# A change to a kernel

A Trainium2 kernel in raw Bass. Each change is traced through the code before it is run; then its result is given, and at the end why.

## The inputs

From the reference program:

~~~python
kernel_name = 'mk_vit_tower_d4_tok_img256_r4_57e772'
~~~

The reference program's inputs, by name, type and shape:

~~~text
x: float32 [128, 64, 64, 3]
L0_tok_input_grid: float32 [64, 64, 2]
L0_tok_P_w: float32 [5, 32]
L0_tok_P_b: float32 [32]
L0_tok_spec_wr: float32 [4, 32, 32, 16, 16]
L0_tok_spec_wi: float32 [4, 32, 32, 16, 16]
L0_tok_conv_w: float32 [4, 32, 32, 3, 3]
L0_tok_conv_b: float32 [4, 32]
L0_tok_Q1_w: float32 [32, 32]
L0_tok_Q1_b: float32 [32]
L0_tok_Q2_w: float32 [32, 1]
L0_tok_Q2_b: float32 [1]
L0_attn_Wq: float32 [64, 64]
L0_attn_bq: float32 [64]
L0_attn_Wk: float32 [64, 64]
L0_attn_bk: float32 [64]
L0_attn_Wv: float32 [64, 64]
L0_attn_bv: float32 [64]
L0_attn_Wl: float32 [64, 64]
L0_attn_bl: float32 [64]
L0_attn_gamma: float32 [64]
L0_attn_beta: float32 [64]
L0_ffn_ln1_w: float32 [64]
L0_ffn_ln2_w: float32 [64]
L0_ffn_wq: float32 [64, 64]
L0_ffn_wk: float32 [32, 64]
L0_ffn_wv: float32 [32, 64]
L0_ffn_wo: float32 [64, 64]
L0_ffn_router_w: float32 [8, 64]
L0_ffn_w1: float32 [8, 170, 64]
L0_ffn_w2: float32 [8, 64, 170]
L0_ffn_w3: float32 [8, 170, 64]
L1_attn_ln1_g: float32 [64]
L1_attn_ln1_b: float32 [64]
L1_attn_qkv_w: float32 [64, 192]
L1_attn_qkv_b: float32 [192]
L1_attn_bias_table: float32 [1023]
L1_attn_scale: float32 []
L1_attn_proj_w: float32 [64, 64]
L1_attn_proj_b: float32 [64]
L1_attn_ln2_g: float32 [64]
L1_attn_ln2_b: float32 [64]
L1_ffn_W1: float32 [64, 256]
L1_ffn_b1: float32 [256]
L1_ffn_Wg: float32 [256, 8]
L1_ffn_bg: float32 [8]
L1_ffn_Wd: float32 [8, 256, 64]
L1_ffn_bd: float32 [8, 64]
L2_attn_ln1_g: float32 [64]
L2_attn_ln1_b: float32 [64]
L2_attn_Wx: float32 [64, 256]
L2_attn_bx: float32 [256]
L2_attn_Wq: float32 [32, 4]
L2_attn_Wk: float32 [32, 4]
L2_attn_Wv: float32 [32, 32]
L2_attn_Wo: float32 [256, 64]
L2_attn_bo: float32 [64]
L2_attn_ln2_g: float32 [64]
L2_attn_ln2_b: float32 [64]
L2_attn_W1: float32 [64, 256]
L2_attn_b1: float32 [256]
L2_attn_W2: float32 [256, 64]
L2_attn_b2: float32 [64]
L2_ffn_sW1: float32 [64, 64]
L2_ffn_sb1: float32 [64]
L2_ffn_sW2: float32 [64, 128]
L2_ffn_sb2: float32 [128]
L2_ffn_sW3: float32 [128, 64]
L2_ffn_sb3: float32 [64]
L2_ffn_eW1: float32 [4, 64, 128]
L2_ffn_eb1: float32 [4, 128]
L2_ffn_eW2: float32 [4, 128, 64]
L2_ffn_eb2: float32 [4, 64]
L2_ffn_eW3: float32 [4, 64, 64]
L2_ffn_eb3: float32 [4, 64]
L2_ffn_gW: float32 [64, 4]
L2_ffn_gb: float32 [4]
L3_attn_Wq: float32 [64, 512]
L3_attn_Wk: float32 [64, 512]
L3_attn_Wv: float32 [64, 512]
L3_attn_Wo: float32 [512, 64]
L3_ffn_Wg: float32 [64, 8]
L3_ffn_bg: float32 [8]
L3_ffn_W1: float32 [8, 64, 128]
L3_ffn_b1: float32 [8, 128]
L3_ffn_W2: float32 [8, 128, 64]
L3_ffn_b2: float32 [8, 64]
~~~

## The kernel

This version passes the check below. Parts that the changes do not touch are left out, as marked.

~~~python
import numpy as np
import concourse.bass as bass
from concourse import mybir
from contextlib import ExitStack
F32 = mybir.dt.float32
ACT = mybir.ActivationFunctionType
ALU = mybir.AluOpType
AX = mybir.AxisListType
IMGS, ROWS, COLS, WID, LAYERS = 128, 64, 64, 32, 4
MX, MY = 16, 16
J = ROWS // 2
PIX = J * COLS
MODES = 2 * MX * MY
CH = 512
NCH = PIX // CH
PAIRS = IMGS // 2
KXT = 4
XT = IMGS * 6 // 128
ET = 1 + XT
# ... lines 20 to 25 stand in the diff
    a = np.arange(8)
    cls = [(px, py) for px in range(2) for py in range(2)]
    j, w = np.arange(16).reshape(4, 4), np.arange(32)
    fwd = np.zeros((4, 4, 32, 4, 2, 8, 8))
    inv = np.zeros((4, 8, 8, 2, 16, 32))
    for k, (px, py) in enumerate(cls):
        kx, ky = 2 * a + px, 2 * a + py
# ... lines 33 to 37 left out
    fwd = fwd.transpose(1, 2, 0, 3, 4, 5, 6).reshape(128, 4, 4, 128)
    inv = inv.reshape(4, 128, CH).transpose(1, 0, 2)
    kx = EVEN_FIRST
# ... lines 41 to 53 left out
def build_tokenizer(nc, x_pairs, grid_rows, embed_w, embed_b, spec_uv, conv_w, conv_b, q1_w, q1_b, q2_w, q2_b,
                    fwd_dram, inv_dram, tw_dram, eye_dram, tok, h_dram, g_dram, m_dram):
    with ExitStack() as ctx:
        sb = lambda n, s: ctx.enter_context(nc.sbuf_tensor(n, s, F32))
        pb = lambda n: ctx.enter_context(nc.psum_tensor(n, [128, CH], F32))
        sem = lambda n: ctx.enter_context(nc.semaphore(n))
        arena = sb("arena", [128, 2 * 8192])
# ... lines 61 to 69 stand in the diff
        eye = sb("eye", [128, 128])
        mode_tile = [sb(f"mode_tile{u}", [128, MX // KXT, 2, 64]) for u in range(2)]
        work = sb("work", [128, 9216])
        x_modes = work[:, 0:8192].rearrange("p (n m) -> p n m", m=MX * MY)
# ... lines 74 to 81 left out
        expand_bd = sb("expand_bd", [128, 128])
# ... lines 83 to 91 left out
        uv = [sb(f"uv{u}", [128, 2, MY, WID]) for u in range(2)]
        twid = [sb(f"twid{u}", [128, 8]) for u in range(2)]
# ... lines 94 to 102 left out
        mbank = [zbank[0], zbank[1], tbank[0], tbank[1]]
        xbank = [gbank[0], gbank[1], abank[0], abank[1]]
# ... lines 105 to 110 stand in the diff
        zeroed = sem("tiles_zeroed")
        zeroed_v = sem("borders_zeroed")
# ... lines 113 to 124 stand in the diff
        expand_dve = sem("expanded_copied_dve")
        x_conv_done = sem("x_conv_done")
        x_conv_ready = sem("x_conv_ready")
        rows_loaded = [sem(f"rows_loaded{u}") for u in range(2)]
        modes_loaded = [sem(f"modes_loaded{u}") for u in range(2)]
        z_done = sem("z_done")
# ... lines 131 to 135 left out
        h_new = sem("h_new")
# ... lines 137 to 139 left out
        cols_folded = sem("cols_folded")
        fwd_done = sem("fwd_done")
        g_ready = sem("g_ready")
        h_stored = [sem(f"h_stored{u}") for u in range(2)]
        g_stored = [sem(f"g_stored{u}") for u in range(2)]
# ... lines 145 to 150 left out
        quarter_in = [sem(f"quarter_loaded{u}") for u in range(2)]
        uv_in = [sem(f"uv_loaded{u}") for u in range(2)]
        part_ready = sem("partial_ready")
        mixw_ready = sem("mix_weights_ready")
        mix_done = sem("mix_done")
        mixed_act = sem("mixed_copied_act")
# ... lines 157 to 163 stand in the diff
                body(i)
        def over_layer(eng, body):
            body(0)
            with eng.Fori(1, NP - 1) as i:
                body(i)
            body(NP - 1)
        def over_head(eng, body):
            body(0)
            body(1)
# ... lines 173 to 178 stand in the diff
            return isinstance(n, int) and n == PAIRS - 1
# ... lines 180 to 215 stand in the diff
            sp.wait_ge(zeroed, NZERO)
            if t == 0:
# ... lines 218 to 223 stand in the diff
                nonlocal n
                sp.dma_start(dst, src).then_inc(consts, 16)
                n += 1
            load(inv[:], inv_dram)
            bias = lambda ap: ap.rearrange("(c o) -> c o", o=1)
            row = lambda ap: ap.rearrange("(o c) -> o c", o=1)
            for g in range(4):
# ... lines 231 to 242 stand in the diff
                    load(embed_t[part, at + 12 + k:at + 13 + k], bias(embed_w[k, :]))
                load(embed_t[part, at + 14:at + 15], bias(embed_b))
            for k in range(4):
                part = slice(32 * k, 32 * k + 32)
                load(q1_bias[part, :], bias(q1_b))
                load(q1_bd[part, part], q1_w)
                load(q2_bd[part, k:k + 1], q2_w)
# ... lines 250 to 298 stand in the diff
                    sp.dma_start(conv_bd[32 * (so + dy):32 * (so + dy) + 32, :, 32 * so:32 * so + 32],
                                 conv_w[bass.ds(l, 1), dy, :, :, :].rearrange("l c x o -> (l c) x o"))\
                        .then_inc(conv_in, 16)
            for k in range(4):
                sp.dma_start(conv_bias[32 * k:32 * k + 32, :],
                             conv_b[bass.ds(l, 1), :].rearrange("l (c o) -> (l c) o", o=1)).then_inc(conv_in, 16)
        NCONV = 10
        def sp_store_rows(sp, u, n, before):
            sp.wait_ge(h_new, NCH * (before + n + 1))
            sp.wait_ge(zeroed, NZERO)
            sp.dma_start(h_dram[bass.ds(n, 1), :, :, :, :].rearrange("a g s c n -> (a g s c) n"),
                         rows_out[u]).then_inc(h_stored[u], 16)
        def sp_store_modes(sp, u, n, before):
            sp.wait_ge(g_ready, before + n + 1)
            sp.wait_ge(zeroed, NZERO)
            sp.dma_start(g_dram[:, :, :, :, bass.ds(2 * n, 2), :].rearrange("s c r q a m -> a (s c) (r q) m"),
                         modes_out[u][:].rearrange("p (k m) -> p k m", k=8)).then_inc(g_stored[u], 16)
        def sp_store_tokens(sp, u, n):
            sp.wait_ge(tok_ready, n + 1)
            sp.wait_ge(zeroed, NZERO)
# ... lines 319 to 322 left out
        def sp_stores(sp, u, n, l):
            if warm(n):
                sp_store_modes(sp, u, n - 2, ET + PAIRS * l)
            if not is_first(n):
                sp_store_rows(sp, 1 - u, n - 1, PAIRS * l)
        def sp_last_stores(sp, l):
# ... lines 329 to 344 stand in the diff
                                 m_dram[bass.ds(n, 1), a, :, :].rearrange("x (t p) c -> p (x t) c", p=128))\
                        .then_inc(modes_loaded[u], 16)
            load_modes_of(0, 0)
            def body(i):
                for u in range(2):
                    n = 2 * i + u
                    if warm(n):
# ... lines 352 to 368 stand in the diff
                            sp.wait_ge(zeroed, NZERO)
                        load_modes_of(1 - u, n + 1)
                    if not last:
                        sp_stores(sp, u, n, l)
                    elif warm(n):
                        sp_store_tokens(sp, u, n - 2)
            over_layer(sp, body)
# ... lines 376 to 384 stand in the diff
                sp.wait_ge(mixed_dve, 32 * l + 2 * (kx + 1))
                sp.wait_ge(zeroed, NZERO)
                px, a = kx // 8, kx % 8
# ... lines 388 to 442 stand in the diff
                layer(l, "mid")
            layer(LAYERS - 1, "last")
            for u in range(2):
                sp.wait_ge(tok_stored[u], 64 * NP)
                sp.wait_ge(h_stored[u], 16 * NP * (LAYERS - 1))
                sp.wait_ge(g_stored[u], 16 * NP * (LAYERS - 1))
                sp.wait_ge(m_stored[u], 16 * 8 * LAYERS)
# ... lines 450 to 458 stand in the diff
            nc.gpsimd.memset(q1_bd[:], 0.0).then_inc(zeroed, 1)
            nc.gpsimd.memset(q2_bd[:], 0.0).then_inc(zeroed, 1)
            nc.gpsimd.memset(conv_bd[:], 0.0).then_inc(zeroed, 1)
        def before_layers(kind, l):
            return ET + PAIRS * l, PAIRS * l
        def pe_inverse(pe, u, i, l, k):
            n = 2 * i + u + PAIRS * l
            if k == 0:
                pe.wait_ge(modes_loaded[u], 32 * (i + NP * l + 1))
# ... lines 468 to 473 left out
        def pe_z(pe, u, i, kind, l, o):
            n = 2 * i + u
            before, layers = before_layers(kind, l)
            c, bank = ORDER[o], zbank[o % 2]
            cols = slice(CH * c, CH * c + CH)
            k = NCH * (n + layers) + o
            if not (isinstance(n, int) and NCH * n + o < 2):
# ... lines 481 to 487 stand in the diff
                                            rows[:, :, 0:COLS], start=True, stop=True)
                last.then_inc(z_done, 1)
                return
            if o == 0:
                pe.wait_ge(rows_loaded[u], 48 * (i + NP * (l - 1) + 1))
            grid = lambda ap: ap.rearrange("p (j w) -> p j w", w=COLS)
            out = [grid(bank[64 * a:64 * a + 64, :]) for a in range(2)]
            src = [grid(rows_in[u][:, a, cols]) for a in range(2)]
            for a in range(2):
                nc.tensor.matmul(out[a], conv_bd[:, 1, :], src[a], start=True, stop=False)
            for a in range(2):
                nc.tensor.matmul(out[a][:, :, 1:COLS], conv_bd[:, 0, :], src[a][:, :, 0:COLS - 1], start=False, stop=False)
            for a in range(2):
                last = nc.tensor.matmul(out[a][:, :, 0:COLS - 1], conv_bd[:, 2, :], src[a][:, :, 1:COLS],
                                        start=False, stop=True)
            last.then_inc(z_done, 1)
# ... lines 504 to 526 left out
        def pe_pair(pe, u, i, kind, l):
            n = 2 * i + u
            before, _ = before_layers(kind, l)
            first = isinstance(n, int) and n == 0
            fold = kind != "last"
            late = fold and not first
            following = not is_last(n)
# ... lines 534 to 547 stand in the diff
                next_inverse(1)
                pe_z(pe, u, i, kind, l, 3)
                pe_head(pe, u, n, 3)
                return
# ... lines 552 to 558 stand in the diff
            if late:
                pe_forward(pe, 1 - u, n - 1, before, 1)
            next_inverse(1)
            pe_z(pe, u, i, kind, l, 3)
# ... lines 563 to 567 left out
        def pe_head(pe, u, n, o):
            first = first_step(n, o)
            if first is not None:
# ... lines 571 to 575 left out
                rows = rows_out[u if o >= 2 else 1 - u]
# ... lines 577 to 597 left out
        def _(pe):
            def run(kind, l):
                def body(i):
                    for u in range(2):
# ... lines 602 to 638 stand in the diff
                            pe.wait_ge(mixed_act if y % 2 == 0 else mixed_dve, 32 * l + 2 * kx - 1 + y // 2)
                        for yy in range(4):
# ... lines 641 to 645 left out
                        last.then_inc(mix_done, 1)
# ... lines 647 to 650 left out
            pe.wait_ge(basis_in, 32)
# ... lines 652 to 660 left out
            for dx in range(3):
                last = nc.tensor.matmul(abank[0][32 * dx:32 * dx + 32, 0:64], embed_t[:], conv_bd[:, dx, :],
# ... lines 663 to 669 stand in the diff
                mix_out(l)
# ... lines 671 to 675 left out
        def _(act):
# ... lines 677 to 703 left out
            def pair(u, n, kind, l, i):
# ... lines 705 to 726 left out
            def run(kind, l):
# ... lines 728 to 731 left out
                if kind != "last":
                    turned_copy(PAIRS - 1 + before_layers(kind, l)[0], 1)
# ... lines 734 to 756 stand in the diff
                        for k, (so, r) in enumerate([(0, 0), (0, 1), (1, 0), (1, 1)]):
                            g = 4 * kx + k
                            if g >= 2:
                                act.wait_ge(mixw_ready, 64 * l + g - 1)
# ... lines 761 to 763 left out
                    if kx >= 1:
                        m = kx - 1
                        for y in (0, 2):
                            act.wait_ge(mix_done, 64 * l + 4 * m + y + 1)
                            if m >= 2:
# ... lines 769 to 774 stand in the diff
                if kind == "first":
                    act.wait_ge(x_conv_done, 1)
                    nc.scalar.activation(x_conv[0:96, :], abank[0][0:96, 0:64], ACT.Identity).then_inc(x_conv_ready, 1)
# ... lines 778 to 787 left out
        def _(dve):
# ... lines 789 to 806 left out
            def new_rows(u, n, kind, l, o):
                before, layers = before_layers(kind, l)
                g = n + before
                if o == 0 and (kind != "first" or warm(n)):
# ... lines 811 to 813 left out
                    elif warm(n):
                        dve.wait_ge(q1_done, NCH * (n - 1))
# ... lines 816 to 819 left out
                dve.wait_ge(z_done, k + 1)
# ... lines 821 to 824 left out
                nc.vector.scalar_tensor_tensor(out=out, in0=out, scalar=0.01, in1=out, op0=ALU.mult, op1=ALU.max)\
                    .then_inc(h_new, 1)
            def fold(u, g, q, h):
# ... lines 828 to 834 stand in the diff
                    up, low = (rows_out[u][:, CH * c:CH * c + CH] for c in (ORDER[2 * q], ORDER[2 * q + 1]))
                    out = [by_row[:, x, :] for x in range(2)]
                if not (isinstance(g, int) and g == 0 and q == 0):
                    dve.wait_ge(cols_folded, 2 * g + q)
                nc.vector.tensor_tensor(out[0], up, low, ALU.add)
                nc.vector.tensor_tensor(out[1], up, low, ALU.subtract).then_inc(rows_folded, 1)
# ... lines 841 to 862 left out
            def pair(u, n, kind, l, i):
# ... lines 864 to 922 left out
            def run(kind, l):
# ... lines 924 to 928 left out
                if kind == "last":
                    for o in range(NCH):
                        head(0, PAIRS, o, NP)
# ... lines 932 to 953 stand in the diff
                            dve.wait_ge(mix_done, 64 * l + 4 * (kx - 1))
                        dve.wait_ge(uv_in[v], 48 * (8 * l + kx // 2 + 1))
                        for k, (so, r) in enumerate([(0, 0), (0, 1), (1, 0), (1, 1)]):
                            dve.wait_ge(part_ready, 64 * l + 4 * kx + k + 1)
                            nc.vector.scalar_tensor_tensor(out=mix_w[v][:, :, r, so, :], in0=uv[v][:, 1 - r, :, :],
                                                           scalar=twid[v][:, 4 * so + 2 * r + 1:4 * so + 2 * r + 2],
                                                           in1=partial[k % 2][:], op0=ALU.mult, op1=ALU.add)\
                                .then_inc(mixw_ready, 1)
                    if kx >= 1:
                        m = kx - 1
                        for y in (1, 3):
                            dve.wait_ge(mix_done, 64 * l + 4 * m + y + 1)
# ... lines 966 to 978 stand in the diff
                if t >= 1:
# ... lines 980 to 982 left out
            dve.wait_ge(consts, 16 * NCONSTS)
# ... lines 984 to 1015 left out
    c["before"] = np.tile((e[None, :] < e[:, None]).astype(np.float32).reshape(1, 64), (128, 1))
# ... lines 1017 to 1026 left out
def block_weights(i):
    w = {}
    col = lambda v: np.asarray(v).reshape(-1, 1)
    row = lambda v: np.broadcast_to(np.asarray(v).reshape(1, -1), (128, np.asarray(v).size))
# ... lines 1031 to 1118 left out
def packed(parts):
    total = sum(np.asarray(v).shape[1] for v in parts.values())
    out, at, where = np.zeros((128, total), np.float32), 0, {}
# ... lines 1122 to 1195 left out
    def sem(self, stage, who):
        return self.sems[stage, who]
# ... lines 1198 to 1201 left out
    def __init__(self, signals, who, eng, stage, it, apart=False):
        self.s, self.who, self.eng, self.stage, self.it, self.apart = signals, who, eng, stage, it, apart
# ... lines 1204 to 1211 left out
def build_blocks(nc, tok, out_dram, weights_dram, consts_dram, where_w, where_c):
    with ExitStack() as ctx:
        sb = lambda n, s: ctx.enter_context(nc.sbuf_tensor(n, s, F32))
        sem = lambda n: ctx.enter_context(nc.semaphore(n))
        wts = sb("weights", [128, weights_dram.shape[1]])
        cst = sb("constants", [128, consts_dram.shape[1]])
        def W(name):
            src, where = (wts, where_w) if name in where_w else (cst, where_c)
            p, at, n = where[name]
# ... lines 1221 to 1235 left out
        banks = [ctx.enter_context(nc.psum_tensor(f"banks{u}", [128, 4, 512], F32)) for u in R]
# ... lines 1237 to 1243 left out
        eye = W("eye")
# ... lines 1245 to 1257 left out
        def moments_vector(d, tag, src, first=None):
# ... lines 1259 to 1281 left out
        def ln_vector(d, tag, src, dst, first=None):
# ... lines 1283 to 1315 left out
        def flip_tensor(p, tag, src, after, bank=0):
# ... lines 1317 to 1332 left out
        at = lambda t: 128 * (2 * (t % 2) + t // 2)
# ... lines 1334 to 1515 left out
        def l0f_tensor(p):
# ... lines 1517 to 1533 left out
            for u in R:
                p.need("act", "v", u)
                p.need("dve", "k", u)
                for b in range(BATCHES):
                    o = slice(64 * (b % 2), 64 * (b % 2) + 64)
                    for g in range(4):
                        rows = slice(32 * g, 32 * g + 16)
# ... lines 1541 to 1584 left out
            for j in range(NTILE + 1):
                if j < NTILE:
                    cols = slice(128 * j, 128 * j + 128)
# ... lines 1588 to 1718 left out
        def small_softmax(d, src, n, after, exp_step, at=96, who="pe", by_half=lambda ap: ap):
# ... lines 1720 to 1738 left out
        def small_exp(a, n, step, at=96):
# ... lines 1740 to 1784 left out
        def weigh_vector(d, t, bank, weight, n, after, bias=None):
# ... lines 1786 to 2376 left out
    scratch = lambda name, shape: nc.dram_tensor(name, shape, F32, kind="Internal").ap()
# ... lines 2378 to 2387 left out
~~~

## The check

Each version is built for the chip and then run in the instruction-level simulator with its race detector on. The run must end, and the outputs must be finite and agree with the reference within bounds. A version can fail by a data race, a semaphore race, a deadlock, NaN or inf, wrong values, a read of memory that it has not written, or a refusal by the build. The simulator fills memory that was never written with NaN and refuses most reads of bytes that still belong to an earlier tile.

## Change 1, to the kernel above

~~~diff
--- before.py
+++ after.py
@@ -20,6 +20,7 @@
 PITCH = COLS + 1
 PLANE = (J + 2) * PITCH + 1
 SPAN = (J - 1) * PITCH + COLS
+RUN = J * PITCH + 1
 ORDER = (0, 2, 1, 3)
 EVEN_FIRST = np.concatenate([np.arange(0, 16, 2), np.arange(1, 16, 2)])
 def tokenizer_constants():
@@ -61,9 +62,9 @@
         modes_q = [arena[:, 8192 * u:8192 * u + 8192].rearrange("p (n m) -> p n m", n=IMGS) for u in range(2)]
         rows_in = [arena[:, 4096 * u:4096 * u + 4096].rearrange("p (a n) -> p a n", a=2) for u in range(2)]
         rows_out = [arena[:, 8448 + 2048 * u:8448 + 2048 * u + 2048] for u in range(2)]
-        planes = [arena[:, 2304 * u:2304 * u + PLANE] for u in range(2)]
-        inner = [arena[:, 2304 * u + PITCH + 1:2304 * u + PITCH + 1 + J * PITCH]
-                 .rearrange("p (j w) -> p j w", w=PITCH)[:, :, 0:COLS] for u in range(2)]
+        planes = [arena[:, 2304 * t:2304 * t + PLANE] for t in range(ET)]
+        inner = [arena[:, 2304 * t + PITCH + 1:2304 * t + PITCH + 1 + J * PITCH]
+                 .rearrange("p (j w) -> p j w", w=PITCH)[:, :, 0:COLS] for t in range(ET)]
         x_rows = [arena[:, 4160 * u:4160 * u + 4160].rearrange("p (a n) -> p a n", a=2) for u in range(2)]
         fwd = sb("fwd_basis", [128, 4, 4, 128])
         inv = sb("inv_basis", [128, 4, CH])
@@ -105,6 +106,8 @@
         scratch = lambda name, shape: nc.dram_tensor(name, shape, F32, kind="Internal").ap()
         x_pad = scratch("x_pad", (PAIRS, 2, 2, 3, PLANE))
         grid_pad = scratch("grid_pad", (2, 3, PLANE))
+        x_slots = scratch("x_slots", (IMGS, 4, 3, RUN))
+        grid_slots = scratch("grid_slots", (4, 3, RUN))
         x_spec = scratch("x_spec", (IMGS, 6, 2, MX * MY))
         grid_spec = scratch("grid_spec", (6, 2, MX * MY))
         consts = sem("consts_loaded")
@@ -113,12 +116,12 @@
         conv_in = sem("conv_weights_loaded")
         q_ready = sem("q_bias_scaled")
         basis_in = sem("basis_loaded")
-        x_in = [sem(f"x_loaded{u}") for u in range(2)]
-        grid_in = sem("grid_loaded")
-        pad_stored = [sem(f"planes_stored{u}") for u in range(2)]
+        tile_in = [sem(f"tile_loaded{t}") for t in range(ET)]
+        pad_stored = sem("planes_stored")
+        slots_stored = sem("slots_stored")
         x_stored = [sem(f"x_modes_stored{u}") for u in range(2)]
         x_modes_in = sem("x_modes_loaded")
-        grid_rows_in = sem("grid_rows_loaded")
+        grid_rows_in = [sem(f"grid_rows_loaded{u}") for u in range(2)]
         x_rows_in = [sem(f"x_rows_loaded{u}") for u in range(2)]
         expanded = sem("modes_expanded")
         expand_act = sem("expanded_copied_act")
@@ -157,7 +160,7 @@
         mixed_dve = sem("mixed_copied_dve")
         m_stored = [sem(f"m_stored{u}") for u in range(2)]
         NP = PAIRS // 2
-        NZERO = 9
+        NZERO = 6 + ET + 1
         def over_pairs(eng, body):
             body(0)
             with eng.Fori(1, NP) as i:
@@ -173,6 +176,8 @@
             with eng.Fori(2, NP - 1) as i:
                 body(i)
             body(NP - 1)
+        def expand_banks(q, i):
+            return xbank if q >= 2 or i % 2 == 0 else mbank
         def is_first(n):
             return isinstance(n, int) and n == 0
         def is_last(n):
@@ -180,36 +185,8 @@
         def warm(n):
             return not (isinstance(n, int) and n < 2)
         x_flat = x_pairs.rearrange("n p x -> (n p) x")
-        pad_flat = x_pad.rearrange("n a s c x -> (n a s c) x")
         spec_flat = x_spec.rearrange("g p r m -> (g p) (r m)")
         tile_buffer = lambda t: (t + 1) % 2
-        def sp_load_tile(sp, t):
-            u = tile_buffer(t)
-            if t == 0:
-                for s in range(2):
-                    sp.dma_start(inner[u][3 * s:3 * s + 2, :, :],
-                                 grid_rows[2 * s:2 * s + 2, :].rearrange("p (j w) -> p j w", w=COLS)).then_inc(grid_in, 16)
-                return
-            if t >= 2:
-                sp.wait_ge(pad_stored[u], 16 * (t // 2))
-                sp.wait_ge(zeroed, NZERO)
-                sp.wait_ge(cols_folded, 2 * (t - 1))
-                sp.wait_ge(zeroed, NZERO)
-            sp.dma_start(inner[u], x_flat[128 * (t - 1):128 * t, :].rearrange("p (j w) -> p j w", w=COLS))\
-                .then_inc(x_in[u], 16)
-        def tile_loaded(eng, t):
-            if t == 0:
-                eng.wait_ge(grid_in, 32)
-            else:
-                eng.wait_ge(x_in[tile_buffer(t)], 16 * ((t + 1) // 2) if t % 2 else 16 * (t // 2))
-        def sp_store_plane(sp, t):
-            u = tile_buffer(t)
-            tile_loaded(sp, t)
-            sp.wait_ge(zeroed, NZERO)
-            if t == 0:
-                sp.dma_start(grid_pad.rearrange("s k x -> (s k) x"), planes[u][0:6, :]).then_inc(pad_stored[u], 16)
-            else:
-                sp.dma_start(pad_flat[128 * (t - 1):128 * t, :], planes[u]).then_inc(pad_stored[u], 16)
         def sp_store_spectrum(sp, t):
             u = tile_buffer(t)
             sp.wait_ge(g_ready, t + 1)
@@ -218,6 +195,36 @@
                 sp.dma_start(grid_spec.rearrange("p r m -> p (r m)"), modes_out[u][0:6, :]).then_inc(x_stored[u], 16)
             else:
                 sp.dma_start(spec_flat[128 * (t - 1):128 * t, :], modes_out[u][:]).then_inc(x_stored[u], 16)
+        pad_flat = x_pad.rearrange("n a s c x -> (n a s c) x")
+        def sp_embed_loads(sp):
+            sp.wait_ge(zeroed, 2)
+            for s in range(2):
+                sp.dma_start(inner[0][3 * s:3 * s + 2, :, :],
+                             grid_rows[2 * s:2 * s + 2, :].rearrange("p (j w) -> p j w", w=COLS)).then_inc(tile_in[0], 16)
+            sp.dma_start(eye[:], eye_dram).then_inc(basis_in, 16)
+            for t in range(1, ET):
+                sp.wait_ge(zeroed, 2 + t)
+                sp.dma_start(inner[t], x_flat[128 * (t - 1):128 * t, :].rearrange("p (j w) -> p j w", w=COLS))\
+                    .then_inc(tile_in[t], 16)
+                if t == 1:
+                    sp.dma_start(fwd[:], fwd_dram).then_inc(basis_in, 16)
+        def tile_loaded(eng, t):
+            eng.wait_ge(tile_in[t], 32 if t == 0 else 16)
+        def sp_store_plane(sp, t):
+            tile_loaded(sp, t)
+            sp.wait_ge(zeroed, NZERO)
+            if t == 0:
+                sp.dma_start(grid_pad.rearrange("s k x -> (s k) x"), planes[t][0:6, :]).then_inc(pad_stored, 16)
+            else:
+                sp.dma_start(pad_flat[128 * (t - 1):128 * t, :], planes[t]).then_inc(pad_stored, 16)
+        def sp_slot(sp, slot):
+            start, rows = ROW_START[slot], ROW_SET[slot]
+            sp.wait_ge(pad_stored, 16 * ET)
+            sp.dma_start(x_slots[:, slot, :, :],
+                         x_pad[:, :, rows, :, start:start + RUN].rearrange("n a c x -> (n a) c x")).then_inc(slots_stored, 16)
+            sp.dma_start(grid_slots[slot, :, :], grid_pad[rows, :, start:start + RUN]).then_inc(slots_stored, 16)
+        ROW_SET = (1, 0, 1, 0)
+        ROW_START = (0, PITCH, PITCH, 2 * PITCH)
         def sp_constants(sp):
             n = 0
             def load(dst, src):
@@ -231,12 +238,12 @@
                 for ri in range(2):
                     for s in range(2):
                         cols = slice(64 * s + 32 * ri, 64 * s + 32 * ri + 32)
-                        at = 32 * g + 6 * ri + 3 * s
-                        load(expand_bd[at:at + 3, cols], embed_w[2:5, :])
-                        load(expand_bd[at + 12:at + 14, cols], embed_w[0:2, :])
-                        load(expand_bd[at + 14:at + 15, cols], row(embed_b))
+                        at = 32 * g + 6 * s + ri
+                        load(expand_bd[at:at + 5:2, cols], embed_w[2:5, :])
+                        load(expand_bd[at + 12:at + 15:2, cols], embed_w[0:2, :])
+                        load(expand_bd[at + 16:at + 17, cols], row(embed_b))
             for r in range(4):
-                part, at = slice(32 * r, 32 * r + 32), 3 * SLOT[r]
+                part, at = slice(32 * r, 32 * r + 32), 3 * r
                 for k in range(3):
                     load(embed_t[part, at + k:at + k + 1], bias(embed_w[2 + k, :]))
                 for k in range(2):
@@ -250,49 +257,36 @@
             load(q2_bias[:], q2_b.rearrange("(o c) -> o c", o=1).broadcast_to([128, 1]))
             assert n == NCONSTS, n
         NCONSTS = 1 + 48 + 24 + 12 + 1
-        SLOT = (0, 2, 1, 3)
-        ROW_SET = (1, 1, 0, 0)
-        ROW_START = (0, PITCH, PITCH, 2 * PITCH)
-        def sp_embed(sp):
-            sp.dma_start(fwd[:], fwd_dram).then_inc(basis_in, 16)
-            sp.dma_start(eye[:], eye_dram).then_inc(basis_in, 16)
-            sp.wait_ge(zeroed, 3)
-            sp_load_tile(sp, 1)
-            sp_load_tile(sp, 0)
-            sp.wait_ge(zeroed, NZERO)
-            sp_constants(sp)
+        def sp_embed_stores(sp):
             for t in range(ET):
                 sp_store_plane(sp, t)
-                if t >= 1:
-                    sp_store_spectrum(sp, t - 1)
-                if t + 2 < ET:
-                    sp_load_tile(sp, t + 2)
-            sp_store_spectrum(sp, ET - 1)
+                sp_store_spectrum(sp, t)
             for u in range(2):
                 sp.wait_ge(x_stored[u], 16 * ((ET + u) // 2))
-                sp.wait_ge(pad_stored[u], 16 * ((ET + u) // 2))
             for g in range(4):
-                for ri in range(2):
-                    at = 32 * g + 6 * ri
-                    sp.dma_start(x_modes[at:at + 6, :, :], x_spec[32 * g:32 * g + 32, :, ri, :].rearrange("g p m -> p g m"))\
-                        .then_inc(x_modes_in, 16)
-                    sp.dma_start(x_modes[at + 12:at + 18, :, :],
-                                 grid_spec[:, ri, :].unsqueeze(1).broadcast_to([6, 32, MX * MY])).then_inc(x_modes_in, 16)
-        def sp_grid_rows(sp):
-            sp.wait_ge(mix_done, 64)
-            for u in range(2):
-                for dx in range(3):
-                    for slot in range(4):
-                        at, start = 32 * dx + 12 + 3 * slot, ROW_START[slot] + dx
-                        plane = grid_pad[ROW_SET[slot], :, start:start + SPAN].unsqueeze(1).broadcast_to([3, 2, SPAN])
-                        sp.dma_start(x_rows[u][at:at + 3, :, 0:SPAN], plane).then_inc(grid_rows_in, 16)
+                at = 32 * g
+                sp.dma_start(x_modes[at:at + 12, :, :], x_spec[32 * g:32 * g + 32, :, :, :].rearrange("g p r m -> (p r) g m"))\
+                    .then_inc(x_modes_in, 16)
+                sp.dma_start(x_modes[at + 12:at + 24, :, :],
+                             grid_spec.rearrange("p r m -> (p r) m").unsqueeze(1).broadcast_to([12, 32, MX * MY]))\
+                    .then_inc(x_modes_in, 16)
+        def sp_grid_rows(sp, u):
+            for dx in range(3):
+                at = 32 * dx + 12
+                sp.dma_start(x_rows[u][at:at + 12, :, 0:SPAN],
+                             grid_slots.rearrange("r k x -> (r k) x")[:, dx:dx + SPAN].unsqueeze(1).broadcast_to([12, 2, SPAN])).then_inc(grid_rows_in[u], 16)
         def sp_x_rows(sp, u, n):
             for dx in range(3):
-                for slot in range(4):
-                    at, start = 32 * dx + 3 * slot, ROW_START[slot] + dx
-                    sp.dma_start(x_rows[u][at:at + 3, :, 0:SPAN],
-                                 x_pad[bass.ds(n, 1), :, ROW_SET[slot], :, start:start + SPAN]
-                                 .rearrange("n a c x -> (n c) a x")).then_inc(x_rows_in[u], 16)
+                sp.dma_start(x_rows[u][32 * dx:32 * dx + 12, :, 0:SPAN],
+                             x_slots[bass.ds(2 * n, 2), :, :, dx:dx + SPAN].rearrange("a r c x -> (r c) a x"))\
+                    .then_inc(x_rows_in[u], 16)
+        def sp_h_rows(sp, u, n):
+            pair = h_dram[bass.ds(n, 1), :, :, :, :]
+            sp.dma_start(rows_in[u][32:96, :, :], pair.rearrange("a g s c n -> (s c) (a g) n")).then_inc(rows_loaded[u], 16)
+            sp.dma_start(rows_in[u][0:32, :, COLS:PIX],
+                         pair[:, :, 1, :, 0:PIX - COLS].rearrange("a g c n -> c (a g) n")).then_inc(rows_loaded[u], 16)
+            sp.dma_start(rows_in[u][96:128, :, 0:PIX - COLS],
+                         pair[:, :, 0, :, COLS:PIX].rearrange("a g c n -> c (a g) n")).then_inc(rows_loaded[u], 16)
         def sp_conv_weights(sp, l):
             for so in range(2):
                 for dy in range(3):
@@ -329,16 +323,21 @@
             sp_store_modes(sp, 0, PAIRS - 2, ET + PAIRS * l)
             sp_store_rows(sp, 1, PAIRS - 1, PAIRS * l)
             sp_store_modes(sp, 1, PAIRS - 1, ET + PAIRS * l)
+        def sp_first_rows(sp, l, kind):
+            if kind == "first":
+                sp.wait_ge(mix_done, 48)
+                sp.wait_ge(slots_stored, 16 * 8)
+                sp_grid_rows(sp, 0)
+                sp_x_rows(sp, 0, 0)
+            else:
+                sp.wait_ge(zeroed_v, l)
+                sp.wait_ge(zeroed, NZERO)
+                sp_h_rows(sp, 0, 0)
         def sp_layer(sp, l, kind):
             last = kind == "last"
             for u in range(2):
                 sp.wait_ge(m_stored[u], 16 * 8 * (l + 1))
                 sp.wait_ge(zeroed, NZERO)
-            if kind == "first":
-                sp_grid_rows(sp)
-            else:
-                sp.wait_ge(zeroed_v, l)
-            sp.wait_ge(zeroed, NZERO)
             def load_modes_of(u, n):
                 for a in range(2):
                     sp.dma_start(mode_tile[u][:, :, a, :],
@@ -352,17 +351,12 @@
                         sp.wait_ge(z_done, NCH * (l * PAIRS + n - 1))
                         sp.wait_ge(zeroed, NZERO)
                     if kind == "first":
-                        sp_x_rows(sp, u, n)
-                    else:
-                        pair = h_dram[bass.ds(n, 1), :, :, :, :]
-                        sp.dma_start(rows_in[u][32:96, :, :], pair.rearrange("a g s c n -> (s c) (a g) n"))\
-                            .then_inc(rows_loaded[u], 16)
-                        sp.dma_start(rows_in[u][0:32, :, COLS:PIX],
-                                     pair[:, :, 1, :, 0:PIX - COLS].rearrange("a g c n -> c (a g) n"))\
-                            .then_inc(rows_loaded[u], 16)
-                        sp.dma_start(rows_in[u][96:128, :, 0:PIX - COLS],
-                                     pair[:, :, 0, :, COLS:PIX].rearrange("a g c n -> c (a g) n"))\
-                            .then_inc(rows_loaded[u], 16)
+                        if isinstance(n, int) and n == 1:
+                            sp_grid_rows(sp, 1)
+                        if not is_first(n):
+                            sp_x_rows(sp, u, n)
+                    elif not is_first(n):
+                        sp_h_rows(sp, u, n)
                     if not is_last(n):
                         if not is_first(n):
                             sp.wait_ge(a_done, 2 * (PAIRS * l + n))
@@ -376,9 +370,40 @@
             if last:
                 for u in range(2):
                     sp_store_tokens(sp, u, PAIRS - 2 + u)
-            else:
-                sp_last_stores(sp, l)
-        def sp_mix(sp, l, first):
+        def sp_load_weights(sp, l, kx):
+            v = kx % 2
+            if kx >= 2:
+                sp.wait_ge(mixw_ready, 64 * l + 4 * (kx - 1))
+                sp.wait_ge(zeroed, NZERO)
+            for s in range(2):
+                sp.dma_start(uv[v][64 * s:64 * s + 64, :, :, :].rearrange("p a y o -> p (a y o)"),
+                             spec_uv[bass.ds(l, 1), kx, :, :].rearrange("l p n -> (l p) n"))\
+                    .then_inc(uv_in[v], 16)
+            sp.dma_start(twid[v][:], tw_dram[kx, :, :]).then_inc(uv_in[v], 16)
+        def sp_load_quarter(sp, q, imgs):
+            for s in range(2):
+                for ri in range(2):
+                    p = 64 * s + 32 * ri
+                    sp.dma_start(modes_q[q % 2][p:p + 32, imgs, :].rearrange("p n m -> p (n m)"),
+                                 g_dram[s, :, ri, q, imgs, :].rearrange("c n m -> c (n m)")).then_inc(quarter_in[q % 2], 16)
+        def sp_turn_of_layers(sp, l):
+            sp.wait_ge(z_done, NCH * PAIRS * l)
+            sp.wait_ge(zeroed, NZERO)
+            for u in range(2):
+                sp.wait_ge(g_stored[u], 16 * (NP * l - 1))
+                sp.wait_ge(zeroed, NZERO)
+            sp_load_quarter(sp, 0, slice(0, IMGS - 4))
+            sp_last_stores(sp, l - 1)
+            sp_load_weights(sp, l, 0)
+            for u in range(2):
+                sp.wait_ge(g_stored[u], 16 * NP * l)
+                sp.wait_ge(zeroed, NZERO)
+            sp_load_quarter(sp, 0, slice(IMGS - 4, IMGS))
+            sp_conv_weights(sp, l)
+            for u in range(2):
+                sp.wait_ge(h_stored[u], 16 * NP * l)
+                sp.wait_ge(zeroed, NZERO)
+        def sp_mix(sp, l, kind):
             def store_mixed(kx):
                 sp.wait_ge(mixed_act, 32 * l + 2 * (kx + 1))
                 sp.wait_ge(zeroed, NZERO)
@@ -388,55 +413,34 @@
                 rows = m_dram[:, :, 256 * px:256 * px + 256, :].rearrange("n g (y a b) c -> (n g) y a (b c)", y=2, a=8)
                 sp.dma_start(rows[:, :, a, :], mixed[kx % 2][:].rearrange("p (y n) -> p y n", y=2))\
                     .then_inc(m_stored[kx % 2], 16)
-            def load_weights(kx):
-                v = kx % 2
-                if kx >= 2:
-                    sp.wait_ge(mixw_ready, 64 * l + 4 * (kx - 1))
-                    sp.wait_ge(zeroed, NZERO)
-                for s in range(2):
-                    sp.dma_start(uv[v][64 * s:64 * s + 64, :, :, :].rearrange("p a y o -> p (a y o)"),
-                                 spec_uv[bass.ds(l, 1), kx, :, :].rearrange("l p n -> (l p) n"))\
-                        .then_inc(uv_in[v], 16)
-                sp.dma_start(twid[v][:], tw_dram[kx, :, :]).then_inc(uv_in[v], 16)
-            def load_modes(q, part):
-                s, ri = part // 2, part % 2
-                p = 64 * s + 32 * ri
-                sp.dma_start(modes_q[q % 2][p:p + 32, :, :], g_dram[s, :, ri, q, :, :]).then_inc(quarter_in[q % 2], 16)
-            load_weights(0)
-            stored = not first
-            if stored:
-                for u in range(2):
-                    sp.wait_ge(g_stored[u], 16 * NP * l)
-                    sp.wait_ge(zeroed, NZERO)
-                    sp.wait_ge(h_stored[u], 16 * NP * l)
-                    sp.wait_ge(zeroed, NZERO)
-                for part in range(4):
-                    load_modes(0, part)
             for kx in range(MX):
-                q, part = kx // 4, kx % 4
                 if kx >= 1:
-                    load_weights(kx)
+                    sp_load_weights(sp, l, kx)
+                if kind == "first" and kx in (2, 4, 6, 8):
+                    sp_slot(sp, kx // 2 - 1)
                 if kx >= 2:
                     store_mixed(kx - 2)
-                if stored and q < 3:
-                    if part == 0 and q >= 1:
-                        sp.wait_ge(mix_done, 64 * l + 16 * q)
+                if kind != "first" and kx % 4 == 0 and kx < 12:
+                    if kx >= 4:
+                        sp.wait_ge(mix_done, 64 * l + 4 * kx)
                         sp.wait_ge(zeroed, NZERO)
-                    load_modes(q + 1, part)
+                    sp_load_quarter(sp, kx // 4 + 1, slice(0, IMGS))
+            sp_first_rows(sp, l, kind)
             store_mixed(MX - 2)
             store_mixed(MX - 1)
         block = ctx.enter_context(nc.Block())
         @block.sync
         def _(sp):
-            sp_embed(sp)
+            sp_embed_loads(sp)
+            sp.wait_ge(zeroed, NZERO)
+            sp_constants(sp)
+            sp_conv_weights(sp, 0)
+            sp_load_weights(sp, 0, 0)
+            sp_embed_stores(sp)
             def layer(l, kind):
                 if kind != "first":
-                    sp.wait_ge(z_done, NCH * PAIRS * l)
-                    sp.wait_ge(zeroed, NZERO)
-                    sp.wait_ge(h_new, NCH * PAIRS * l)
-                    sp.wait_ge(zeroed, NZERO)
-                sp_conv_weights(sp, l)
-                sp_mix(sp, l, kind == "first")
+                    sp_turn_of_layers(sp, l)
+                sp_mix(sp, l, kind)
                 sp_layer(sp, l, kind)
             layer(0, "first")
             with sp.Fori(1, LAYERS - 1) as l:
@@ -450,9 +454,10 @@
         @block.gpsimd
         def _(pool):
             nc.gpsimd.memset(planes[0], 0.0).then_inc(zeroed, 1)
-            nc.gpsimd.memset(planes[1], 0.0).then_inc(zeroed, 1)
-            pool.wait_ge(zeroed, 2)
-            nc.gpsimd.memset(inner[1], 1.0).then_inc(zeroed, 1)
+            pool.wait_ge(zeroed, 1)
+            nc.gpsimd.memset(inner[0], 1.0).then_inc(zeroed, 1)
+            for t in range(1, ET):
+                nc.gpsimd.memset(planes[t], 0.0).then_inc(zeroed, 1)
             nc.gpsimd.memset(expand_bd[:], 0.0).then_inc(zeroed, 1)
             nc.gpsimd.memset(embed_t[:], 0.0).then_inc(zeroed, 1)
             nc.gpsimd.memset(x_conv[:], 0.0).then_inc(zeroed, 1)
@@ -481,7 +486,9 @@
                 pe.wait_ge(z_full, k - 1)
             if kind == "first":
                 if o == 0:
-                    pe.wait_ge(x_rows_in[u], 192 * (i + 1))
+                    pe.wait_ge(x_rows_in[u], 48 * (i + 1))
+                    if isinstance(n, int) and n < 2:
+                        pe.wait_ge(grid_rows_in[u], 48)
                 for a in range(2):
                     rows = x_rows[u][:, a, 8 * PITCH * c:8 * PITCH * c + 8 * PITCH].rearrange("p (j w) -> p j w", w=PITCH)
                     last = nc.tensor.matmul(bank[64 * a:64 * a + 64, :].rearrange("p (j w) -> p j w", w=COLS), x_conv[:],
@@ -534,14 +541,16 @@
             def next_inverse(k):
                 if following:
                     pe_inverse(pe, 1 - u, i + u, l, k)
+            pe_z(pe, u, i, kind, l, 0)
             if first:
+                pe_z(pe, u, i, kind, l, 1)
                 pe_inverse(pe, u, i, l, 0)
                 pe_inverse(pe, u, i, l, 1)
-            pe_z(pe, u, i, kind, l, 0)
             if not fold:
                 pe_head(pe, u, n, 0)
                 next_inverse(0)
-                pe_z(pe, u, i, kind, l, 1)
+                if not first:
+                    pe_z(pe, u, i, kind, l, 1)
                 pe_head(pe, u, n, 1)
                 pe_z(pe, u, i, kind, l, 2)
                 pe_head(pe, u, n, 2)
@@ -552,7 +561,8 @@
             if late:
                 pe_forward(pe, 1 - u, n - 1, before, 0)
             next_inverse(0)
-            pe_z(pe, u, i, kind, l, 1)
+            if not first:
+                pe_z(pe, u, i, kind, l, 1)
             if late:
                 pe_flip(pe, n - 1, before, 1)
             pe_z(pe, u, i, kind, l, 2)
@@ -602,37 +612,40 @@
                         pe_pair(pe, u, i, kind, l)
                 over_layer(pe, body)
                 pe_last(pe, kind, l)
-            def expand(q):
-                for i in range(4):
-                    n = 4 * q + i
-                    if n == 0:
-                        pe.wait_ge(consts, 16 * NCONSTS)
-                        pe.wait_ge(x_modes_in, 16 * 16)
-                        pe.wait_ge(g_ready, ET)
-                    else:
-                        pe.wait_ge(expand_act, n)
-                        pe.wait_ge(expand_dve, n)
-                    for g in range(4):
-                        rows = slice(32 * g, 32 * g + 24)
-                        last = nc.tensor.matmul(xbank[g][:], expand_bd[rows, :],
-                                                x_modes[rows, 8 * i:8 * i + 8, 64 * q:64 * q + 64], start=True, stop=True)
-                    last.then_inc(expanded, 1)
+            def expand(q, i):
+                n = 4 * q + i
+                if n == 0:
+                    pe.wait_ge(consts, 16 * NCONSTS)
+                    pe.wait_ge(x_modes_in, 16 * 8)
+                    pe.wait_ge(g_ready, ET)
+                elif n >= 2:
+                    pe.wait_ge(expand_act, n - 1 if q < 2 else n)
+                    pe.wait_ge(expand_dve, n - 1 if q < 2 else n)
+                banks = expand_banks(q, i)
+                for g in range(4):
+                    rows = slice(32 * g, 32 * g + 24)
+                    last = nc.tensor.matmul(banks[g][:], expand_bd[rows, :],
+                                            x_modes[rows, 8 * i:8 * i + 8, 64 * q:64 * q + 64], start=True, stop=True)
+                last.then_inc(expanded, 1)
             def mix(l, first):
                 if not first:
                     pe.wait_ge(h_new, NCH * PAIRS * l)
                 pe.wait_ge(turned_copied, 2 * ET + 2 * PAIRS * l)
                 if first:
-                    expand(0)
-                    expand(1)
+                    for q in range(2):
+                        for i in range(4):
+                            expand(q, i)
                 for kx in range(MX):
                     q = kx // 4
-                    if first and kx in (6, 10):
-                        expand(kx // 4 + 1)
+                    if first and 4 <= kx < 12:
+                        expand(q + 1, kx % 4)
                     if kx % 4 == 0 and first:
-                        pe.wait_ge(expand_act, 4 * (q + 1))
-                        pe.wait_ge(expand_dve, 4 * (q + 1))
+                        pe.wait_ge(expand_act, max(8, 4 * (q + 1)))
+                        pe.wait_ge(expand_dve, max(8, 4 * (q + 1)))
+                    elif kx % 4 == 0 and q % 2 == 0:
+                        pe.wait_ge(quarter_in[0], 16 * (12 * (l - 1) + (8 if q == 0 else 12)))
                     elif kx % 4 == 0:
-                        pe.wait_ge(quarter_in[q % 2], 16 * 4 * (2 * (l - 1) + q // 2 + 1))
+                        pe.wait_ge(quarter_in[1], 16 * (8 * (l - 1) + (4 if q == 1 else 8)))
                     pe.wait_ge(mixw_ready, 64 * l + 4 * (kx + 1))
                     for y in range(4):
                         if kx >= 1:
@@ -663,7 +676,6 @@
                                         start=True, stop=True)
             last.then_inc(x_conv_done, 1)
             pe.wait_ge(x_conv_ready, 1)
-            pe.wait_ge(grid_rows_in, 16 * 24)
             run("first", 0)
             with pe.Fori(1, LAYERS - 1) as l:
                 mix(l, False)
@@ -734,23 +746,21 @@
                 else:
                     scaled(PAIRS, 0)
                     scaled(PAIRS, 1)
-            def expand_copy(q):
+            def expand_copy(q, i):
                 if q >= 2:
                     act.wait_ge(mix_done, 16 * (q - 1))
-                for i in range(4):
-                    act.wait_ge(expanded, 4 * q + i + 1)
-                    for g in range(2):
-                        at = 32 * g + 8 * i
-                        last = nc.scalar.activation(modes_q[q % 2][:, at:at + 8, :].rearrange("p n m -> p (n m)"),
-                                                    xbank[g][:], ACT.Identity)
-                    last.then_inc(expand_act, 1)
+                act.wait_ge(expanded, 4 * q + i + 1)
+                for g in range(2):
+                    at = 32 * g + 8 * i
+                    last = nc.scalar.activation(modes_q[q % 2][:, at:at + 8, :].rearrange("p n m -> p (n m)"),
+                                                expand_banks(q, i)[g][:], ACT.Identity)
+                last.then_inc(expand_act, 1)
             def mix(l, first):
                 if first:
-                    expand_copy(0)
-                    expand_copy(1)
+                    for q in range(2):
+                        for i in range(4):
+                            expand_copy(q, i)
                 for kx in range(MX + 1):
-                    if first and kx in (6, 10):
-                        expand_copy(kx // 4 + 1)
                     if kx < MX:
                         v = kx % 2
                         act.wait_ge(uv_in[v], 48 * (8 * l + kx // 2 + 1))
@@ -769,6 +779,8 @@
                                 act.wait_ge(m_stored[m % 2], 16 * (8 * l + m // 2))
                             nc.scalar.activation(mixed[m % 2][:, CH * y:CH * y + CH], mbank[y][:], ACT.Identity)\
                                 .then_inc(mixed_act, 1)
+                    if first and 4 <= kx < 12:
+                        expand_copy(kx // 4 + 1, kx % 4)
             def layer(l, kind):
                 mix(l, kind == "first")
                 act.wait_ge(conv_in, 16 * NCONV * (l + 1))
@@ -828,7 +840,7 @@
                 if h is None:
                     if q == 0:
                         tile_loaded(dve, g)
-                    up, low = (inner[u][:, 8 * c:8 * c + 8, :] for c in (ORDER[2 * q], ORDER[2 * q + 1]))
+                    up, low = (inner[g][:, 8 * c:8 * c + 8, :] for c in (ORDER[2 * q], ORDER[2 * q + 1]))
                     out = [by_row[:, x, :].rearrange("p (j w) -> p j w", w=COLS) for x in range(2)]
                 else:
                     dve.wait_ge(h_new, NCH * h + 2 * q + 2)
@@ -932,22 +944,21 @@
                 else:
                     g, stores = late_part(1, PAIRS - 1, kind, l, NP - 1)
                     modes_copy(1, g, stores)
-            def expand_copy(q):
+            def expand_copy(q, i):
                 if q >= 2:
                     dve.wait_ge(mix_done, 16 * (q - 1))
-                for i in range(4):
-                    dve.wait_ge(expanded, 4 * q + i + 1)
-                    for g in range(2, 4):
-                        at = 32 * g + 8 * i
-                        last = nc.vector.tensor_copy(modes_q[q % 2][:, at:at + 8, :].rearrange("p n m -> p (n m)"), xbank[g][:])
-                    last.then_inc(expand_dve, 1)
+                dve.wait_ge(expanded, 4 * q + i + 1)
+                for g in range(2, 4):
+                    at = 32 * g + 8 * i
+                    last = nc.vector.tensor_copy(modes_q[q % 2][:, at:at + 8, :].rearrange("p n m -> p (n m)"),
+                                                 expand_banks(q, i)[g][:])
+                last.then_inc(expand_dve, 1)
             def mix(l, first):
                 if first:
-                    expand_copy(0)
-                    expand_copy(1)
+                    for q in range(2):
+                        for i in range(4):
+                            expand_copy(q, i)
                 for kx in range(MX + 1):
-                    if first and kx in (6, 10):
-                        expand_copy(kx // 4 + 1)
                     if kx < MX:
                         v = kx % 2
                         if kx >= 2:
@@ -966,13 +977,14 @@
                             if m >= 2:
                                 dve.wait_ge(m_stored[m % 2], 16 * (8 * l + m // 2))
                             nc.vector.tensor_copy(mixed[m % 2][:, CH * y:CH * y + CH], mbank[y][:]).then_inc(mixed_dve, 1)
+                    if first and 4 <= kx < 12:
+                        expand_copy(kx // 4 + 1, kx % 4)
+                    if not first and kx == 13:
+                        for u in range(2):
+                            nc.vector.memset(rows_in[u][0:32, :, 0:COLS], 0.0)
+                            last = nc.vector.memset(rows_in[u][96:128, :, PIX - COLS:PIX], 0.0)
+                        last.then_inc(zeroed_v, 1)
                 dve.wait_ge(mix_done, 64 * (l + 1))
-                if first:
-                    return
-                for u in range(2):
-                    nc.vector.memset(rows_in[u][0:32, :, 0:COLS], 0.0)
-                    last = nc.vector.memset(rows_in[u][96:128, :, PIX - COLS:PIX], 0.0)
-                last.then_inc(zeroed_v, 1)
             for t in range(ET):
                 u = tile_buffer(t)
                 fold(u, t, 0, None)
~~~

### Trace

1. The hunks, in order.
- `RUN = J * PITCH + 1` = 32*65+1 = 2081.
- `planes`, `inner`: ET tiles in `arena` instead of 2.
- New DRAM scratch `x_slots`, `grid_slots`.
- Semaphores: `tile_in[t]`, one `pad_stored`, `slots_stored`, `grid_rows_in[u]`.
- `NZERO = 6 + ET + 1`; `expand_banks` alternates `xbank` and `mbank`.
- Embed loads and plane stores rewritten, `sp_slot` new; `expand_bd` and `x_modes` rows and `embed_t` columns permuted.
- `sp_embed_stores`: its `pad_stored` wait is gone.
- `x_rows` loads come from the slots; first rows load early, inside `sp_mix`.
- Turn of layers: quarter 0 loads in two parts.
- Pool memsets, PE order of `pe_z` against `pe_inverse`, `expand` one step at a time, border memsets at `kx == 13`.

2. Zero counts. XT = 128*6//128 = 6, so ET = 7 and NZERO = 14. Pool increments: `planes[0]`, `inner[0]`, `planes[1..6]` make 8; `expand_bd`, `embed_t`, `x_conv`, `q1_bd`, `q2_bd`, `conv_bd` make 14. Tile t waits `zeroed, 2 + t`; `planes[1]` is the third increment. `pool.wait_ge(zeroed, 1)` orders the overlapping memset of `inner[0]`. This closes.

3. Bounds. PLANE = 34*65+1 = 2211; `planes[6]` covers 13824 to 16035 of 16384. The slot start 2*65 plus 2081 is 2211, and `dx` 2 plus SPAN 2079 is 2081. Both fit exactly.

4. Is the row permutation consistent? New `ROW_SET` (1,0,1,0) and `ROW_START` (0,P,P,2P) are the old lists read through `SLOT = (0, 2, 1, 3)`, and `embed_t` now uses `3 * r`. In `expand_bd`, row parity s, channel c, part ri is row 6s+2c+ri; `x_modes` loads `(p r)` with p = 3s+c, giving the same number. Grid rows are 12+6s+2k+ri, and the bias row `at + 16` is k = 2, the plane of ones. Maximum row 23 of 24. Values agree.

5. Load counts. `x_modes_in`: 4 groups of 2, 128. `x_rows_in[u]`: 3 DMAs per pair, 48. `grid_rows_in[u]`: 48. `slots_stored`: 8 DMAs, 128. `tile_in[0]`: 32. Each wait equals its total.

6. Quarters. `quarter_in[0]` gets 8 DMAs for q=0 and 4 for q=2, 12 per layer; waits are 12(l-1)+8 and 12(l-1)+12. `quarter_in[1]` gets 4 and 4. q=2 is issued only after `mix_done` 64l+16, so it cannot fill q=0's count. The early part reads images 0..123 after `g_stored[u]` at 16*(NP*l-1); the last store of each u is issued afterwards by `sp_last_stores`, so the count is exact. `modes_q[0]` is columns 0..8191, free after `z_done`; `rows_out` begins at 8448, and quarter 1 waits for `h_stored`. This closes.

7. Expand. n=0 uses `xbank`, n=1 `mbank`, n=2 `xbank` after `expand_act` 1, n=7 after 6. For q≥2 only `xbank` is used, waiting n. The mix at kx=0 waits max(8,4)=8, so `mbank` is drained. At kx=4 expand n=8 is issued; ACT and DVE copy it after the m=3 copies, needing `mix_done` 16, which kx=3 has met. At kx=8, n=12 needs `mix_done` 32. No cycle.

8. Early rows. `sp_first_rows` waits `mix_done` 48, so q=2 has finished with `modes_q[0]`; `x_rows[0]` is 0..4159. `x_rows[1]` reaches 8319, into `modes_q[1]`, but loads only in `sp_layer` after all `m_stored`. For later layers DVE at kx=13 has waited `mix_done` 64l+52 before the border memsets, and SP waits `zeroed_v, l`. This closes.

9. PE order. `pe_z` 0 and 1 of pair 0 now precede `pe_inverse`, whose `modes_loaded` wait implied that `mbank[0]` and `mbank[1]`, which are the `zbank` pair, had drained. `mix_out(l)` stands between mix and run, but its body is left out, so whether it holds the drain waits is undetermined. ACT's side is covered at layer 0 by `x_conv_ready`.

10. Planes against `modes_q`. All seven planes lie inside `modes_q[0]` and `modes_q[1]`. The stores read them: `sp.dma_start(pad_flat[...], planes[t]).then_inc(pad_stored, 16)`. The next writers are ACT and DVE in `expand_copy(0, i)` and `(1, i)`, writing both `modes_q` buffers before the kx loop. Which wait separates them? The copies wait `expanded`; PE waits `consts`, `x_modes_in` 128, `g_ready` 7 and `turned_copied`. `x_modes` loads follow only `x_stored[u]`; the removed line `sp.wait_ge(pad_stored[u], ...)` stood there. The sole remaining wait is in `sp_slot`, reached on SP at kx=2, which gates nothing in the first eight expand copies. Any hidden indexed use of `pad_stored` could not survive, since it is now one semaphore.

11. Does the queue supply the order instead? The spectrum store of tile 6 is issued after the plane store of tile 6, on the same SP queue. The Trainium skill (DMA: Bandwidth & Descriptors) says that on one SDMA engine a semaphore's increment lands after that engine's earlier writes, but that completion is not FIFO per issuing engine, and names the completion semaphore as the ordering an author has. With all 16 engines in the 128-partition spectrum store, hardware could in practice have finished the plane reads. A detector that orders accesses through semaphores has no edge from a plane store to the copy. The earlier code waited for `pad_stored[u]` before a same-queue DMA reload of a plane, and splits store semaphores by buffer, which fits DMAs treated as unordered.

12. Timing does not rescue an edge-based detector: `planes[6]` is stored just before the last spectrum, and the expand copies of q=1 (8192..16383) write over it with no wait on its completion.

13. Weighing. Counts, shapes, permutations and slot reuse close. The fault met first is the unordered pair of step 10: DMA reads of `planes` against ACT and DVE writes of `modes_q`, from the removed `pad_stored` wait. It is present on every schedule unless same-queue order counts as an ordering. Step 9 is only possible, behind unseen lines. The forecast is a data race.

Verdict before the run: it fails with a data race (chance of passing: 33 in 100).

### Result

The version passed the check. It also gave the right result on a Trainium2 chip.

## Why change 1 passed

A near version failed with a semaphore race:

~~~text
SemaphoreRace: SP (I-402) increments semaphore 118:grid_rows_loaded from 48 to 64 and is not ordered after PE (I-2315)'s wait for it >= 48, which can be met by SP (I-378) (incremented it to 16), SP (I-379) (incremented it to 32), SP (I-380) (incremented it to 48) and also by SP (I-379) (incremented it to 32), SP (I-380) (incremented it to 48) and this update: on hardware the wait may pass after either.
~~~

From that version to this one:

~~~diff
--- before.py
+++ after.py
@@ -122,5 +122,5 @@
         x_stored = [sem(f"x_modes_stored{u}") for u in range(2)]
         x_modes_in = sem("x_modes_loaded")
-        grid_rows_in = sem("grid_rows_loaded")
+        grid_rows_in = [sem(f"grid_rows_loaded{u}") for u in range(2)]
         x_rows_in = [sem(f"x_rows_loaded{u}") for u in range(2)]
         expanded = sem("modes_expanded")
@@ -198,5 +198,5 @@
         pad_flat = x_pad.rearrange("n a s c x -> (n a s c) x")
         def sp_embed_loads(sp):
-            sp.wait_ge(zeroed, 3)
+            sp.wait_ge(zeroed, 2)
             for s in range(2):
                 sp.dma_start(inner[0][3 * s:3 * s + 2, :, :],
@@ -275,5 +275,5 @@
                 at = 32 * dx + 12
                 sp.dma_start(x_rows[u][at:at + 12, :, 0:SPAN],
-                             grid_slots.rearrange("r k x -> (r k) x")[:, dx:dx + SPAN].unsqueeze(1).broadcast_to([12, 2, SPAN])).then_inc(grid_rows_in, 16)
+                             grid_slots.rearrange("r k x -> (r k) x")[:, dx:dx + SPAN].unsqueeze(1).broadcast_to([12, 2, SPAN])).then_inc(grid_rows_in[u], 16)
         def sp_x_rows(sp, u, n):
             for dx in range(3):
@@ -489,5 +489,5 @@
                     pe.wait_ge(x_rows_in[u], 48 * (i + 1))
                     if isinstance(n, int) and n < 2:
-                        pe.wait_ge(grid_rows_in, 48 * (n + 1))
+                        pe.wait_ge(grid_rows_in[u], 48)
                 for a in range(2):
                     rows = x_rows[u][:, a, 8 * PITCH * c:8 * PITCH * c + 8 * PITCH].rearrange("p (j w) -> p j w", w=PITCH)
~~~

The easiest place to break was the grid rows. `sp_grid_rows(sp, 0)` runs early, inside `sp_mix`; `sp_grid_rows(sp, 1)` runs at n = 1 in `sp_layer`, where `if warm(n)` is false, so no `z_done` wait holds it behind PE. In the near version both used one semaphore. Its message says that I-402 takes it from 48 to 64 unordered with PE's wait for 48, which I-379, I-380 and I-402 could meet without I-378. Here `grid_rows_in[u]` is per buffer: three DMAs of 16 make exactly 48, which `pe.wait_ge(grid_rows_in[u], 48)` needs in full.

The rule, in the message and in the Trainium skill (DMA: Bandwidth & Descriptors), is that increments of DMAs in flight must not stand in for one another.

The removed `pad_stored[u]` wait also needed cover. That page says that within one queue of one SDMA engine, a later descriptor's completion means an earlier one has finished reading, though not writing. The last plane and spectrum stores span 128 partitions, so all 16 engines; `x_stored` then leads through `x_modes_in` and `expanded` to the copies. That the checker credits this same rule is likely; no message names it. Writes to `x_pad` still have `sp.wait_ge(pad_stored, 16 * ET)`.

The trace in hindsight. The forecast was wrong. The waits that step 10 lists are right, but steps 11 and 12 drew the wrong conclusion from them: "A detector that orders accesses through semaphores has no edge from a plane store to the copy." The hazard there is a write after a DMA's read, but step 11 applied the rule about completed writes. The cited page's sentence on finished reading, together with `sp_store_plane(sp, t)` before `sp_store_spectrum(sp, t)` on one queue and the exact `x_stored` totals (48 for u = 0, 64 for u = 1), would have closed it. Step 11 even noted that hardware could have finished the reads, then assumed, on no more than the earlier code's waits, that the checker gives no credit. Step 13 did except the case that "same-queue order counts as an ordering", and the pass fits that exception; its forecast of a data race is what falls.

Step 5's count of 48 per `grid_rows_in[u]` is right, but it did not ask whether the second buffer's load could be in flight during the first wait, which is why the split matters. The printed counts of steps 2, 3, 6, 7 and 8 recount correctly.

To carry over. When a store's wait is removed before its source is overwritten, check whether a later DMA on the same queue and the same engines is waited for, since that covers the store's reads of its source. When loads into two buffers can be in flight together, check that each buffer's wait has its own semaphore, or that every increment a wait does not count is ordered after that wait or after the increments it counts.
